# A change to a kernel

A Trainium2 kernel in raw Bass. Each change is traced through the code before it is run; then its result is given, and at the end why.

## The inputs

From the reference program:

~~~python
kernel_name = 'mk_prb_d1_jaxref_r8_60b734'
~~~

The reference program's inputs, by name, type and shape:

~~~text
L0_attn_hidden_states: float32 [1, 1024, 512]
L0_attn_q_a_w: float32 [512, 192]
L0_attn_q_a_norm_w: float32 [192]
L0_attn_q_b_w: float32 [192, 6144]
L0_attn_kv_a_w: float32 [512, 128]
L0_attn_kv_a_norm_w: float32 [64]
L0_attn_kv_b_w: float32 [64, 8192]
L0_attn_o_w: float32 [4096, 512]
L0_attn_idx_wq_w: float32 [512, 2048]
L0_attn_idx_wk_w: float32 [512, 128]
L0_attn_idx_weights_w: float32 [512, 16]
L0_ffn_router_w: float32 [8, 512]
L0_ffn_router_b: float32 [8]
L0_ffn_A: float32 [8, 16, 512]
L0_ffn_Bm: float32 [8, 512, 16]
~~~

## The kernel

This version passes the check below. Parts that the changes do not touch are left out, as marked.

~~~python
from contextlib import ExitStack
import numpy as np
import concourse.bass as bass
from concourse import mybir
F32 = mybir.dt.float32
F16 = mybir.dt.float16
ALU = mybir.AluOpType
ACT = mybir.ActivationFunctionType
AX = mybir.AxisListType
P = 128
S, HID = 1024, 512
NT = S // P
KT = HID // P
H, NOPE, ROPE, VD = 32, 128, 64, 128
NP = H // 2
QR, KVR = 192, 64
IH, ID, TOPK = 16, 128, 128
E, R = 8, 16
EPS = 1e-5
SCALING = 8.0 / R
C_Q, C_KV, C_IW, C_R, C_H = 0, QR, QR + KVR + ROPE, QR + KVR + ROPE + IH, QR + KVR + ROPE + IH + E
CW = C_H + E * R
NEG = -1e30
TAKEN = -3e38
HALF_TAKEN = -2e38
X_S, W_S, IQ_S, QL_S, WQ_S, Q_S, K_S = 64.0, 128.0, 32.0, 32.0, 64.0, 16.0, 16.0
# ... lines 27 to 33 stand in the diff
ARENA = 15040
def block_kernel(nc, x, wcat, wik, wiq, qbT, wkT, wvT, qpe, ow, bm, qnorm, kvnorm, rbias,
                 cosq, sinq, cosk, sink, ident_d, causal_d, out):
    with ExitStack() as ctx:
        def sb(name, shape, dt=F32):
            return ctx.enter_context(nc.sbuf_tensor(name, shape, dt))
        def sem(name):
            return ctx.enter_context(nc.semaphore(name))
        big = sb("big", [P, 2, NP, S], F16)
        iq = big[:, :, 0:IH, :]
        w1hi = sb("w1hi", [P, NP, 256], F16)
        w1lo = sb("w1lo", [P, NP, 256], F16)
        w2s = sb("w2s", [P, NP, 256], F16)
        TOFF = [P * t * (t + 1) // 2 for t in range(NT + 1)]
        bias = sb("bias", [P, TOFF[NT]])
        cq = sb("cq", [P, S])
        sq = sb("sq", [P, S])
        keyT = sb("keyT", [P, 2, 2, S], F16)
        val = sb("val", [P, 2, NT, KVR], F16)
        qlT = sb("qlT", [P, 4, S], F16)
        hwT = sb("hwT", [P, 2, S], F16)
        bmp = sb("bmp", [P, 2, HID], F16)
        ikT = sb("ikT", [P, 2, S], F16)
        ident = sb("ident", [P, P])
        causal = sb("causal", [P, P])
        m8 = sb("m8", [P, 3, 8])
        small = sb("small", [P, 512])
        arena = sb("arena", [P, ARENA])
        def view(at, n, dt=F32):
            words = n if dt == F32 else n // 2
            assert at + words <= ARENA
            v = arena[:, at:at + words]
            return v if dt == F32 else v.bitcast(dt)
        half0 = big[:, 0, :, :].rearrange("p a b -> p (a b)")
        half1 = big[:, 1, :, :].rearrange("p a b -> p (a b)")
        x_sb = half0[:, 0:2 * NT * HID].bitcast(F32).rearrange("p (t d) -> p t d", t=NT)
        xn = half0[:, 8192:8192 + 4 * HID].bitcast(F32).rearrange("p (u d) -> p u d", u=2)
        wc = half1[:, 0:2 * KT * CW].bitcast(F32).rearrange("p (k n) -> p k n", k=KT)
        wcp = half1[:, 2 * KT * CW:4 * KT * CW].rearrange("p (s k n) -> p s k n", s=2, k=KT)
        wk32 = half1[:, 4 * KT * CW:4 * KT * CW + 2 * KT * ID].bitcast(F32).rearrange("p (k n) -> p k n", k=KT)
        bm32 = half1[:, 4 * KT * CW + 2 * KT * ID:4 * KT * CW + 2 * KT * ID + 2 * HID].bitcast(F32)
        xnT = view(0, 2 * KT * S, F16).rearrange("p (s k q) -> p s k q", s=2, k=KT)
        proj = view(4096, NT * CW).rearrange("p (t n) -> p t n", t=NT)
        o = 4096 + NT * CW
        qn = w1hi[:].bitcast(F32).rearrange("p a b -> p (a b)").rearrange("p (t n) -> p t n", t=NT)
        relu_a = view(o, 2 * S).rearrange("p (u n) -> p u n", u=2)
        kc = view(o + 2048, NT * 192).rearrange("p (t n) -> p t n", t=NT)
        tmp = view(o + 2048 + 1536, NT * QR).rearrange("p (t n) -> p t n", t=NT)
        o += 2048 + 1536 + 1536
        sqd = kc[:, 0:4, :]
        wq32 = view(o, 2 * HID).rearrange("p (u k n) -> p u k n", u=2, k=KT)
        wqp = view(o + 1024, 4 * HID, F16).rearrange("p (u s k n) -> p u s k n", u=2, s=2, k=KT)
        wikp = keyT[:, 0, 0, :].rearrange("p (s k n) -> p s k n", s=2, k=KT)
        relu_b = view(o, 2 * S).rearrange("p (u n) -> p u n", u=2)
        src3 = (relu_b[:, 0, 0:CH], relu_b[:, 1, 0:CH], relu_b[:, 0, CH:S])
        vo32 = view(o, 2 * HID).rearrange("p (u n) -> p u n", u=2)
        qb_s = view(0, 2 * 512).rearrange("p (u h r) -> p u h r", u=2, h=2)
        wk_s = view(1024, 2 * 128).rearrange("p (u h r) -> p u h r", u=2, h=2)
# ... lines 92 to 98 stand in the diff
        rt = view(6144, S)
        pr = view(7168, 4 * S).rearrange("p (u k) -> p u k", u=4)
        pT = view(11264, 4 * S, F16).rearrange("p (u s k) -> p u s k", u=2, s=2)
        op = view(13312, NT * P).rearrange("p (k r) -> p k r", k=NT)
        lat32 = view(13312 + NT * P, CH)
        xr = view(0, 2 * HID).rearrange("p (u n) -> p u n", u=2)
        res = view(2 * HID, 2 * HID).rearrange("p (u n) -> p u n", u=2)
        wvo = []
        for w_ in (w1hi, w1lo, w2s):
            wvo += [w_[:].rearrange("p a b -> p (a b)")[:, 1024 * j:1024 * (j + 1)].rearrange("p (s n) -> p s n", s=2)
                    for j in range(4)]
        for w_ in (cq, sq):
            wvo += [w_[:].bitcast(F16)[:, 1024 * j:1024 * (j + 1)].rearrange("p (s n) -> p s n", s=2) for j in range(2)]
        wvo_d = nc.dram_tensor("wvo_parts", [NP, P, 2 * HID], F16, kind="Internal").ap()
        st = small[:, 0:NT * 6].rearrange("p (t n) -> p t n", t=NT)
        mv = small[:, 48:64].rearrange("p (t n) -> p t n", t=NT)
        ve = small[:, 64:72]
        sd = small[:, 72:80]
        rstd = small[:, 80:88]
        ssq = small[:, 88:104].rearrange("p (w t) -> p w t", w=2)
        sdn = small[:, 104:120].rearrange("p (w t) -> p w t", w=2)
        rsn = small[:, 120:136].rearrange("p (w t) -> p w t", w=2)
        gm = small[:, 136:144]
        gden = small[:, 144:152]
        grd = small[:, 152:160]
        gl = small[:, 160:224].rearrange("p (t e) -> p t e", t=NT)
        gmx = small[:, 224:288].rearrange("p (t e) -> p t e", t=NT)
        gw = small[:, 288:352].rearrange("p (t e) -> p t e", t=NT)
        rbs = small[:, 352:360]
        nmax = small[:, 360:364]
        rsum = small[:, 364:380].rearrange("p (h t) -> p h t", h=2)
        rinv = small[:, 380:388]
# ... lines 131 to 138 left out
        sk = ckv[:, 512:1024].bitcast(F32).rearrange("p (t j) -> p t j", t=NT)
        psS = [ctx.enter_context(nc.psum_tensor(f"psS{u}", [P, S], F32)) for u in range(2)]
        psT = [ctx.enter_context(nc.psum_tensor(f"psT{u}", [P, CH], F32)) for u in range(3)]
        psO = ctx.enter_context(nc.psum_tensor("psO", [P, CH], F32))
        tr_bank = [psT[2], psO]
        TR_JOBS, TR_FROM = 10, IH - 6
        def tr_jobs_after(n):
            j = 2 * (n - (TR_FROM + 1))
            return range(max(j, 0), j + 2)
        q0_bank = [psS[j // 2][:, (j % 2) * CH:(j % 2 + 1) * CH] for j in range(4)]
        ld_x = [sem(f"ld_x{c}") for c in range(3)]
        ld_wc = sem("ld_wc"); ld_id = sem("ld_id"); ld_c = sem("ld_c"); ld_cq = sem("ld_cq")
        wc_hi = sem("wc_hi"); wc_lo = sem("wc_lo")
        st_done = sem("st_done"); ve_done = sem("ve_done"); sd_done = sem("sd_done"); rs_done = sem("rs_done")
        xn_done = sem("xn_done"); xT_done = sem("xT_done"); xhi_done = sem("xhi_done"); xlo_done = sem("xlo_done")
        pj_mm = sem("pj_mm"); pj_done = sem("pj_done")
        wik_lo = sem("wik_lo")
        ik_mm = sem("ik_mm"); ik_hi = sem("ik_hi"); ik_lo = sem("ik_lo")
        ld_wq = [sem("ld_wq0"), sem("ld_wq1")]
        wq_sc = sem("wq_sc"); wq_hi = sem("wq_hi"); wq_lo = sem("wq_lo")
        iq_mm = sem("iq_mm"); iq_hi = sem("iq_hi"); iq_lo = sem("iq_lo")
        idx_init = sem("idx_init"); idx_mm = sem("idx_mm"); relu_done = sem("relu_done"); acc_done = sem("acc_done"); sum_done = sem("sum_done")
        tk_max = sem("tk_max"); tk_rep = sem("tk_rep"); mask_done = sem("mask_done")
        nrm = sem("nrm"); sq_done = sem("sq_done"); n_sqrt = sem("n_sqrt"); g_exp = sem("g_exp"); g_sub = sem("g_sub")
        tr_mm = sem("tr_mm"); tr_hi = sem("tr_hi"); tr_lo = sem("tr_lo"); v_hi = sem("v_hi"); v_lo = sem("v_lo")
        kc_done = sem("kc_done"); qn_done = sem("qn_done"); hw_done = sem("hw_done")
        ld_qw = [sem("ld_qw0"), sem("ld_qw1")]
        qw_mm = sem("qw_mm"); qw_hi = sem("qw_hi"); qw_lo = sem("qw_lo"); wt_done = sem("wt_done");
        s_mm = sem("s_mm"); max_done = sem("max_done"); exp_done = sem("exp_done")
        t_mm = sem("t_mm"); p_hi = sem("p_hi"); p_lo = sem("p_lo"); av_mm = sem("av_mm")
        ri_done = sem("ri_done"); o_done = sem("o_done")
# ... lines 170 to 176 stand in the diff
        fin_mm = sem("fin_mm"); fin_done = sem("fin_done"); stored = [sem("stored0"), sem("stored1")]
        stood = {}
        def wait_alone(eng, semaphore, value):
            if eng not in stood:
                stood[eng] = sem(f"stood{len(stood)}")
            eng.wait_ge(semaphore, value).then_inc(stood[eng], 1)
        block = ctx.enter_context(nc.Block())
        ds = bass.ds
        NB = [t + 1 for t in ORDER]
        NCH = [(b + 3) // 4 for b in NB]
        CUM = [sum(NCH[:k]) for k in range(9)]
        CPH = CUM[8]
        assert CPH % 2 == 0
        def chunks_before(head, k):
            return head * CPH + CUM[k]
        AHEAD = 3
        ROPE_AT = 8
        Q_AT, O_AT = {0: 0, 2: 1, 4: 2, 9: 3}, {5: 0, 8: 1}
        RING = []
        for s_ in range(16):
            RING += [("T", s_, c) for c in range(NCH[s_ % 8])]
            RING += [("Q", Q_AT[s_])] if s_ in Q_AT else []
            RING += [("O", O_AT[s_])] if s_ in O_AT else []
        RING_AT = {use: n for n, use in enumerate(RING)}
        USES = len(RING)
        VAR = "A"
        def at_step(n):
            while RING[n][0] != "T":
                n -= 1
            return RING[n][1]
        assert USES % 3 == 0
        def bank_of(*use):
            return psT[RING_AT[use] % 3]
# ... lines 210 to 212 left out
        def _(sp):
# ... lines 214 to 237 left out
            with sp.Fori(1, IH // 2) as i:
                load_iq(2 * i, 0, 0, False)
                load_iq(2 * i + 1, 1, 0, False)
            with sp.Fori(0, IH // 2) as i:
# ... lines 242 to 246 left out
                    wait_alone(sp, qw_lo, 4 * p - 4)
                sp.dma_start(qb_s[:, u], qbT[:, ds(2 * p, 2), :]).then_inc(ld_qw[u], 16)
                sp.dma_start(wk_s[:, u], wkT[:, ds(2 * p, 2), :]).then_inc(ld_qw[u], 16)
                sp.dma_start(pe_s[:, u].rearrange("p k (h r) -> p k h r", h=2),
                             qpe[:, :, ds(2 * p, 2), :]).then_inc(ld_qw[u], 16)
            load_qw(0, 0, True)
            load_qw(1, 1, True)
            with sp.Fori(1, NP // 2) as i:
                load_qw(2 * i, 0, False)
                load_qw(2 * i + 1, 1, False)
            def swap(p):
                wait_alone(sp, raw_done, 2 * p + 2)
                if not (isinstance(p, int) and p == 0):
                    wait_alone(sp, rot, 3 * p)
                sp.dma_start(swp[0:P:2, :], raw[1:P:2, :]).then_inc(sw_done, 16)
                sp.dma_start(swp[1:P:2, :], raw[0:P:2, :]).then_inc(sw_done, 16)
            ow_v = ow.rearrange("(h d) n -> d h n", d=P)
            def load_ow(p, u, first):
                if not first:
                    wait_alone(sp, vo_mm, p - (OW_DEEP - 1))
                sp.dma_start(ow_s[:, u], ow_v[:, ds(2 * p, 2), :]).then_inc(ld_ow[u], 16)
                sp.dma_start(wv_s[:, u], wvT[:, ds(2 * p, 2), :]).then_inc(ld_ow[u], 16)
            def store_vo(p, u):
                wait_alone(sp, vo_lo, p + 1)
                sp.dma_start(wvo_d[ds(p, 1)].rearrange("a p n -> (a p) n"),
                             vo_s[:, u].rearrange("p s n -> p (s n)")).then_inc(vo_st[u], 16)
            wait_alone(sp, sum_done, 2 * IH)
            wait_alone(sp, tr_mm, TR_JOBS)
            wait_alone(sp, v_lo, 1)
            for u in range(OW_DEEP):
                load_ow(u, u, True)
            swap(0)
# ... lines 279 to 291 stand in the diff
                             wvo_d[4 * j:4 * j + 4].rearrange("a p n -> p a n")).then_inc(ld_vo, 16)
            wait_alone(sp, rot, 3 * NP)
            for j, w_ in enumerate((cq, sq)):
                sp.dma_start(w_[:].bitcast(F16).rearrange("p (a n) -> p a n", a=2),
                             wvo_d[12 + 2 * j:14 + 2 * j].rearrange("a p n -> p a n")).then_inc(ld_vo, 16)
            wait_alone(sp, s_mm, 16 * NP)
            def rows(t, u, first):
                if not first:
                    wait_alone(sp, fin_done, t - 1)
                sp.dma_start(xr[:, u], x[ds(t * P, P), :]).then_inc(ld_xr[u], 16)
            def store(t, u):
                wait_alone(sp, fin_done, t + 1)
                sp.dma_start(out[ds(t * P, P), :], res[:, u]).then_inc(stored[u], 16)
            rows(0, 0, True)
            rows(1, 1, True)
            with sp.Fori(1, NT // 2) as i:
                store(2 * i - 2, 0)
                rows(2 * i, 0, False)
                store(2 * i - 1, 1)
                rows(2 * i + 1, 1, False)
            store(NT - 2, 0)
            store(NT - 1, 1)
            for u in range(2):
                wait_alone(sp, stored[u], 16 * NT // 2)
        @block.tensor
        def _(pe):
            mm = nc.tensor.matmul
            pe.wait_ge(ld_id, 16)
            def rows_T(t, u, first):
                pe.wait_ge(xn_done, t + 1)
                if not first:
                    pe.wait_ge(xlo_done, t - 1)
                for k in range(KT):
                    last = nc.tensor.transpose(psT[u][:, k * P:(k + 1) * P], xn[:, u, k * P:(k + 1) * P], ident[:])
                last.then_inc(xT_done, 1)
            def rows_proj(t, u, first):
# ... lines 328 to 331 left out
                for k in range(KT):
                    for a, b in ((0, 0), (0, 1), (1, 0)):
                        last = mm(psS[u][:, 0:CW], xnT[:, a, k, ds(t * P, P)], wcp[:, b, k, :],
# ... lines 335 to 343 left out
            with pe.Fori(1, NT // 2 - 1) as i:
# ... lines 345 to 358 left out
            for c in range(2):
                indexer(psT[c][:], wikp, c, ik_mm)
            def iq_head(q, u, c, first):
# ... lines 362 to 364 left out
                indexer(psT[u][:], wqp[:, u], c, iq_mm)
# ... lines 366 to 395 left out
            with pe.Fori(1, TR_FROM // 2) as i:
# ... lines 397 to 409 left out
            with pe.Fori(0, IH // 2 - 1) as i:
# ... lines 411 to 416 left out
            def qw_pair(p, u, first):
# ... lines 418 to 420 left out
                for h in range(2):
                    for k in range(2):
                        last = mm(psT[u][:, 128 * k + 64 * (1 - h):128 * k + 64 * (2 - h)],
# ... lines 424 to 432 left out
            with pe.Fori(1, IH // 2) as i:
# ... lines 434 to 438 left out
                mm(bank, w1hi[:, p, ws], qlT[:, 0, cs], start=True, stop=False)
                mm(bank, w1hi[:, p, ws], qlT[:, 1, cs], start=False, stop=False)
                mm(bank, w1lo[:, p, ws], qlT[:, 0, cs], start=False, stop=False)
                mm(bank, w2s[:, p, ws], qlT[:, 2, cs], start=False, stop=False)
                mm(bank, w2s[0:64, p, ws], qlT[0:64, 3, cs], start=False, stop=True).then_inc(qp_mm if j < 2 else qa_mm, 1)
            def scores(p, v, s, fresh):
                h, k = s // 8, s % 8
                t = ORDER[k]
                kw = P * (t + 1)
                if s == 0:
                    pe.wait_ge(q_rot, 2 * p + 2)
                    pe.wait_ge(qa_lo, 4 * p + 4)
                if not fresh:
                    pe.wait_ge(max_done, 16 * p + s - 1)
                for a, b in ((0, 0), (0, 1), (1, 0)):
                    for c in range(0, kw, CH):
                        w = min(CH, kw - c)
                        last = mm(psS[k % 2][:, c:c + w], Q[:, v, a, h, t * P:(t + 1) * P], keyT[:, b, h, c:c + w],
                                  start=(a, b) == (0, 0), stop=(a, b) == (1, 0))
                last.then_inc(s_mm, 1)
            pe.wait_ge(qw_lo, 4 * NP)
            pe.wait_ge(tr_lo, TR_JOBS)
            pe.wait_ge(relu_done, 7 * IH)
            for j in range(4):
                q_job(q0_bank[j], 0, j)
            def vo_pair(p, u, first):
                pe.wait_ge(ld_ow[u], 32 if first else 32 // OW_DEEP * (p - u) + 32)
                if not (first and u < 2):
                    pe.wait_ge(vo_hi, 2 * p - 2)
                for h in range(2):
                    last = mm(psT[u % 2][64 * h:64 * (h + 1), :], wv_s[:, u, h, :], ow_s[:, u, h, :], start=True, stop=True)
# ... lines 470 to 480 stand in the diff
                    m -= 3
                if m < 0 and first:
                    return
                if m < 0:
                    p, m = p - 1, m + USES
                what, at, *c = RING[m]
                if what == "T":
                    pe.wait_ge(p_lo, chunks_before(2 * p + at // 8, at % 8) + c[0] + 1)
                elif what == "O":
                    pe.wait_ge(ot_lo, 2 * p + at - 1)
                elif at in (0, 1):
                    pe.wait_ge(raw_done, 2 * p + at + 3)
                else:
                    pe.wait_ge(qa_hi, 6 * p + 3 * at + 3)
            def values(head, k):
                pe.wait_ge(p_lo, chunks_before(head, k + 1))
                if k == 0 and not (isinstance(head, int) and head == 0):
                    pe.wait_ge(o_done, head)
                dst = psO[:, k * KVR:(k + 1) * KVR]
                for j in range(NB[k]):
                    for n, (a, b) in enumerate(((0, 0), (0, 1), (1, 0))):
                        last = mm(dst, pT[:, k % 2, a, j * P:(j + 1) * P], val[:, b, j, :],
                                  start=j == 0 and n == 0, stop=j == NB[k] - 1 and n == 2)
                last.then_inc(av_mm, 1)
            def out_T(bank, p, c):
                pe.wait_ge(o_done, 2 * p + 2)
                for j in range(4):
                    last = nc.tensor.transpose(bank[:, j * P:(j + 1) * P], op[:, ORDER.index(4 * c + j), :], ident[:])
                last.then_inc(ot_mm, 1)
            def extras(p, s, first, last_pair):
                for n, (what, at, *c) in enumerate(RING):
                    if what == "Q" and at_step(n) == s and not last_pair:
                        wait_bank(p, n, first, last_pair)
                        q_job(psT[n % 3][:], p + 1, at)
                    elif what == "O" and at_step(n) == s and not first:
                        wait_bank(p, n, first, last_pair)
                        out_T(psT[n % 3], p - 1, at)
            def pair(p, v, first, last_pair):
                for s in range(16):
                    k = s % 8
                    pe.wait_ge(exp_done, 16 * p + s + 1)
                    for c in range(NCH[k]):
                        n = RING_AT[("T", s, c)]
                        wait_bank(p, n, first, last_pair)
                        for j in range(4 * c, min(4 * c + 4, NB[k])):
                            last = nc.tensor.transpose(psT[n % 3][:, (j % 4) * P:(j % 4 + 1) * P],
# ... lines 527 to 544 left out
            with pe.Fori(0, NP // 2 - 1) as i:
                pair(2 * i + 1, 1, False, False)
                pair(2 * i + 2, 0, False, False)
            pair(NP - 1, 1, False, True)
# ... lines 549 to 558 left out
            pe.wait_ge(ld_vo, 80)
            pe.wait_ge(max_done, 16 * NP)
            pe.wait_ge(ot_lo, 2 * NP - 2)
            products(0, 0, range(NP - 1))
            pe.wait_ge(p_lo, H * CPH)
            for c in range(2):
                out_T(psT[c], NP - 1, c)
            products(1, 1, range(NP - 1))
            pe.wait_ge(ot_lo, 2 * NP)
            for u in range(2):
                products(u, u, [NP - 1])
                experts(u, u)
            with pe.Fori(1, NT // 2) as i:
                for u in range(2):
                    pe.wait_ge(fin_done, 2 * i + (u - 1))
                    products(2 * i + u, u, range(NP))
                    experts(2 * i + u, u)
        @block.scalar
        def _(act):
            def copy(dst, src, scale):
                return nc.scalar.activation(dst, src, ACT.Copy, scale=scale)
            act.wait_ge(ve_done, 1)
            nc.scalar.activation(sd[:, 0:2], ve[:, 0:2], ACT.Sqrt).then_inc(sd_done, 1)
            def rows_hi(t, u):
                act.wait_ge(xT_done, t + 1)
                copy(xnT[:, 0, :, ds(t * P, P)], psT[u][:].rearrange("p (k q) -> p k q", k=KT), X_S).then_inc(xhi_done, 1)
            def rows_pj(t, u):
                act.wait_ge(pj_mm, t + 1)
                copy(proj[:, t, :], psS[u][:, 0:CW], 1.0 / (X_S * W_S)).then_inc(pj_done, 1)
# ... lines 588 to 601 left out
            copy(wcp[:, 0], wc, W_S).then_inc(wc_hi, 1)
# ... lines 603 to 610 left out
            with act.Fori(1, NT // 2 - 1) as i:
# ... lines 612 to 616 left out
            copy(wikp[:, 0], wk32, W_S).then_inc(wc_hi, 1)
            copy(bmp[:, 0, :], bm32, B_S).then_inc(wc_hi, 1)
            def weights(q, u, first):
                act.wait_ge(ld_wq[u], 16 if first else 8 * (q - u) + 16)
                copy(wqp[:, u, 0], wq32[:, u], W_S).then_inc(wq_hi, 1)
                copy(wq32[:, u], wq32[:, u], W_S).then_inc(wq_hi, 1)
# ... lines 623 to 636 left out
            for c in range(2):
                act.wait_ge(ik_mm, c + 1)
                copy(ikT[:, 0, c * CH:(c + 1) * CH], psT[c][:], sc).then_inc(ik_hi, 1)
            rsc = IH ** -0.5 * ID ** -0.5 / (IQ_S * IQ_S)
            def iq_hi_(n, q, u, c, last=False):
                act.wait_ge(iq_mm, q + 1)
                copy(iq[:, 0, n, c * CH:(c + 1) * CH], psT[u][:], sc).then_inc(iq_hi, 1)
# ... lines 644 to 661 left out
            with act.Fori(1, TR_FROM // 2) as i:
                for u in range(2):
                    first_relu(2 * i + u, u, False, False)
            def transposed(job):
# ... lines 666 to 668 left out
                copy(dst[:, (job % 2) * CH:(job % 2 + 1) * CH], tr_bank[job % 2][:], s).then_inc(tr_hi, 1)
# ... lines 670 to 674 left out
            copy(val[:, 0], kc[:, :, KVR:2 * KVR], K_S).then_inc(v_hi, 1)
# ... lines 676 to 686 left out
            with act.Fori(1, IH // 2 - 2) as i:
# ... lines 688 to 691 left out
            def third_relu(n, u, first):
# ... lines 693 to 697 left out
                act.wait_ge(qw_mm, n + 1)
                copy(w1hi[:, n, 0:128], pe_s[:, u, 0, :], WQ_S).then_inc(qw_hi, 1)
                copy(w2s[:, n, 0:128], pe_s[:, u, 1, :], WQ_S).then_inc(qw_hi, 1)
                copy(w1hi[:, n, 128:256], psT[u][:, 0:128], WQ_S).then_inc(qw_hi, 1)
                copy(w2s[:, n, 128:256], psT[u][:, 128:256], WQ_S).then_inc(qw_hi, 1)
            act.wait_ge(wq_lo, 2 * IH)
            act.wait_ge(iq_mm, 2 * IH)
            for u in range(2):
                third_relu(u, u, True)
            with act.Fori(1, IH // 2) as i:
                for u in range(2):
                    third_relu(2 * i + u, u, False)
            qs = 1.0 / (QL_S * WQ_S)
            def q_evac(bank, p, v, j):
                cs = slice((j % 2) * CH, (j % 2 + 1) * CH)
                if j < 2:
                    act.wait_ge(qp_mm, 2 * p + j + 1)
                    if j == 0 and not (isinstance(p, int) and p == 0):
                        act.wait_ge(rot, 3 * p)
                    copy(raw[:, cs], bank, qs * Q_S).then_inc(raw_done, 1)
                else:
                    act.wait_ge(qa_mm, 2 * p + j - 1)
                    copy(Q[64:128, v, 0, 0, cs], bank[64:128, :], qs * Q_S).then_inc(qa_hi, 1)
                    copy(Q[0:64, v, 0, 1, cs], bank[0:64, :], qs * Q_S).then_inc(qa_hi, 1)
                    if not (isinstance(p, int) and p == 0 and j == 2):
                        act.wait_ge(qa_lo, 4 * p + 2 * j - 4)
                    copy(lat32, bank, qs * Q_S).then_inc(qa_hi, 1)
            act.wait_ge(sum_done, 5 * IH)
            act.wait_ge(qw_lo, 4 * NP)
            for j in range(4):
                q_evac(q0_bank[j], 0, 0, j)
# ... lines 729 to 742 stand in the diff
                act.wait_ge(max_done, 16 * p + s + 1)
                nc.scalar.activation(pr[:, k % 4, 0:kw], pr[:, k % 4, 0:kw], ACT.Exp, bias=nmax[:, k % 4:k % 4 + 1],
                                     scale=-1.0, accum_out=rsum[:, h, k:k + 1]).then_inc(exp_done, 1)
            def p_hi_chunk(bank, p, s, c, fresh):
                h, k = s // 8, s % 8
                w = P * min(4, NB[k] - 4 * c)
                act.wait_ge(t_mm, chunks_before(2 * p + h, k) + c + 1)
                if c == 0 and not fresh:
                    act.wait_ge(av_mm, 16 * p + s - 1)
                copy(pT[:, k % 2, 0, c * CH:c * CH + w], bank[:, 0:w], PR_S).then_inc(p_hi, 1)
            def ot_evac(bank, p, c):
                act.wait_ge(ot_mm, 2 * p + c + 1)
                copy(big[:, 0, p, c * CH:(c + 1) * CH], bank[:], O_S / (PR_S * K_S)).then_inc(ot_hi, 1)
            def pair(p, v, first, last_pair):
                for n, (what, at, *c) in enumerate(RING):
                    if what == "T":
                        p_hi_chunk(psT[n % 3], p, at, c[0], first and at < 2)
                        if c[0] == NCH[at % 8] - 1:
                            if at + AHEAD - 1 < 16:
                                exp_step(p, at + AHEAD - 1)
                            elif not last_pair:
                                exp_step(p + 1, at + AHEAD - 17)
                    elif what == "Q" and not last_pair:
                        q_evac(psT[n % 3][:], p + 1, 1 - v, at)
                    elif what == "O" and not first:
# ... lines 768 to 775 stand in the diff
                pair(2 * i + 2, 0, False, False)
            pair(NP - 1, 1, False, True)
            for c in range(2):
                ot_evac(psT[c], NP - 1, c)
        @block.vector
        def _(dve):
            v = nc.vector
            count = {}
            def link(ins, s=nrm):
                count[s] = count.get(s, 0) + 1
                ins.then_inc(s, 1)
                dve.wait_ge(s, count[s])
            def low(dst, src, scale, hi):
                return v.scalar_tensor_tensor(out=dst, in0=src, scalar=scale, in1=hi, op0=ALU.mult, op1=ALU.subtract)
            def stats(c, a, b):
                dve.wait_ge(ld_x[c], 16)
                for t in range(a, b):
                    v.bn_stats(st[:, t, :], x_sb[:, t, :]).then_inc(st_done, 1)
                dve.wait_ge(st_done, a + b)
                for t in range(a, b):
                    v.bn_aggr(mv[:, t, :], st[:, t, :]).then_inc(st_done, 1)
                dve.wait_ge(st_done, 2 * b)
                v.tensor_scalar(ve[:, a:b], mv[:, a:b, 1], EPS, None, ALU.add).then_inc(ve_done, 1)
            def deviations(c, a, b):
                dve.wait_ge(sd_done, c + 1)
                v.reciprocal(rstd[:, a:b], sd[:, a:b]).then_inc(rs_done, 1)
                dve.wait_ge(rs_done, c + 1)
            def rows_n(t, u, first):
                if not first:
                    dve.wait_ge(xT_done, t - 1)
                v.tensor_scalar(xn[:, u, :], x_sb[:, t, :], mv[:, t, 0:1], rstd[:, ds(t, 1)],
                                ALU.subtract, ALU.mult).then_inc(xn_done, 1)
            def rows_lo(t, u):
                dve.wait_ge(xhi_done, t + 1)
                low(xnT[:, 1, :, ds(t * P, P)], psT[u][:].rearrange("p (k q) -> p k q", k=KT), X_S,
# ... lines 811 to 826 left out
            with dve.Fori(1, NT // 2 - 1) as i:
# ... lines 828 to 839 left out
            v.tensor_tensor(gl, gl, gm.unsqueeze(2).broadcast_to([P, NT, E]), ALU.subtract).then_inc(g_sub, 1)
# ... lines 841 to 845 left out
            for c in range(2):
                dve.wait_ge(ik_hi, c + 1)
                low(ikT[:, 1, c * CH:(c + 1) * CH], psT[c][:], sc, ikT[:, 0, c * CH:(c + 1) * CH]).then_inc(ik_lo, 1)
            dve.wait_ge(idx_init, 2)
            def iq_lo_(n, q, u, c):
                dve.wait_ge(iq_hi, q + 1)
                cs = slice(c * CH, (c + 1) * CH)
                low(iq[:, 1, n, cs], psT[u][:], sc, iq[:, 0, n, cs]).then_inc(iq_lo, 1)
# ... lines 854 to 882 left out
            with dve.Fori(1, TR_FROM // 2) as i:
# ... lines 884 to 923 left out
            with dve.Fori(1, IH // 2 - 1) as i:
# ... lines 925 to 931 left out
            def third(n, u, first):
# ... lines 933 to 940 left out
                low(w1lo[:, n, 128:256], psT[u][:, 0:128], WQ_S, w1hi[:, n, 128:256]).then_inc(qw_lo, 1)
                low(w2s[64:128, n, 128:256], psT[u][64:128, 128:256], WQ_S, w2s[64:128, n, 128:256]).then_inc(qw_lo, 1)
            for u in range(2):
                third(u, u, True)
            with dve.Fori(1, IH // 2) as i:
# ... lines 946 to 964 left out
            with dve.Fori(3, IH // 2) as i:
# ... lines 966 to 970 left out
            def row_max(p, s, fresh):
                k = s % 8
                t, kw = ORDER[k], P * NB[k]
# ... lines 974 to 989 left out
                dve.wait_ge(exp_done, 8 * (2 * p + h) + 8)
                v.reciprocal(rinv, rsum[:, h, :]).then_inc(ri_done, 1)
            def head_out(p, h):
                head = 2 * p + h
                dve.wait_ge(av_mm, 8 * head + 8)
                dve.wait_ge(ri_done, head + 1)
                if not (isinstance(p, int) and p == 0):
                    dve.wait_ge(ot_mm, 2 * p)
                v.tensor_tensor(op[:, :, h * KVR:(h + 1) * KVR], psO[:].rearrange("p (k r) -> p k r", k=NT),
                                rinv.unsqueeze(2).broadcast_to([P, NT, KVR]), ALU.mult).then_inc(o_done, 1)
            def ot_low(bank, p, c):
                dve.wait_ge(ot_hi, 2 * p + c + 1)
                low(big[:, 1, p, c * CH:(c + 1) * CH], bank[:], O_S / (PR_S * K_S),
                    big[:, 0, p, c * CH:(c + 1) * CH]).then_inc(ot_lo, 1)
            def pair(p, v_, first, last_pair):
                for n, (what, at, *c) in enumerate(RING):
                    if what == "T":
                        new_head = at % 8 == 0 and not (first and at == 0)
                        ended = (p if at else p - 1, 0 if at else 1)
                        if new_head and c[0] == 0:
                            head_inv(*ended)
                        p_low_chunk(psT[n % 3], p, at, c[0])
                        if new_head and c[0] == NCH[0] - 1:
                            head_out(*ended)
                        if c[0] == NCH[at % 8] - 1:
                            if at + AHEAD < 16:
                                row_max(p, at + AHEAD, first and at + AHEAD < 4)
                            elif not last_pair:
                                row_max(p + 1, at + AHEAD - 16, False)
                        if at == ROPE_AT and c[0] == NCH[at % 8] - 1 and not last_pair:
                            rope_hi(p + 1, 1 - v_)
                    elif what == "O" and not first:
                        ot_low(psT[n % 3], p - 1, at)
            for s in range(3):
                row_max(0, s, True)
            pair(0, 0, True, False)
            with dve.Fori(0, NP // 2 - 1) as i:
                pair(2 * i + 1, 1, False, False)
                pair(2 * i + 2, 0, False, False)
            pair(NP - 1, 1, False, True)
            head_inv(NP - 1, 1)
            head_out(NP - 1, 1)
            for c in range(2):
                ot_low(psT[c], NP - 1, c)
            def final(t, u, first):
                dve.wait_ge(fin_mm, t + 1)
                dve.wait_ge(ld_xr[u], 16 if first else 8 * (t - u) + 16)
                if not first:
                    dve.wait_ge(stored[u], 8 * (t - u))
                v.scalar_tensor_tensor(out=res[:, u], in0=psS[u][:, 0:CH], scalar=1.0 / OUT_S, in1=xr[:, u],
                                       op0=ALU.mult, op1=ALU.add).then_inc(fin_done, 1)
            final(0, 0, True)
            final(1, 1, True)
            with dve.Fori(1, NT // 2) as i:
                final(2 * i, 0, False)
                final(2 * i + 1, 1, False)
        @block.gpsimd
        def _(pool):
            g = nc.gpsimd
            g.memset(eps_t, EPS).then_inc(eps_ok, 1)
            g.memset(bias[:], 0.0).then_inc(idx_init, 1)
            pool.wait_ge(idx_init, 1)
            pool.wait_ge(ld_c, 16 * n_const)
            for t in range(NT):
                ins = g.tensor_copy(bias[:, TOFF[t + 1] - P:TOFF[t + 1]], causal[:])
            ins.then_inc(idx_init, 1)
            def wq_parts(q, u):
                pool.wait_ge(wq_hi, 2 * q + 2)
                g.tensor_tensor(wqp[:, u, 1], wq32[:, u], wqp[:, u, 0], ALU.subtract).then_inc(wq_lo, 1)
# ... lines 1059 to 1074 left out
            def key_rope():
# ... lines 1076 to 1079 left out
                for at in (0, 2 * KVR):
                    ko = kc[:, :, at:at + ROPE].rearrange("p t (j two) -> p t j two", two=2)
                    link(g.tensor_tensor(ko[:, :, :, 0], t4[:, :, 0], t4[:, :, 1], ALU.subtract))
# ... lines 1083 to 1104 left out
            with pool.Fori(3, IH // 2 + 1) as i:
# ... lines 1106 to 1121 left out
            with pool.Fori(1, IH // 2 - 2) as i:
# ... lines 1123 to 1128 left out
            def third_sums(n, first):
                for g_, t in enumerate(GROUPS[2]):
                    join(src3[g_], t, 3 * n + (2 * IH + g_), 0 if first else 3)
            third_sums(0, True)
            third_sums(1, False)
            with pool.Fori(1, IH // 2) as i:
                for u in range(2):
                    third_sums(2 * i + u, False)
            pool.wait_ge(ld_cq, 32)
            def rope_turn(p):
                pool.wait_ge(raw_done, 2 * p + 2)
                if not (isinstance(p, int) and p == 0):
                    pool.wait_ge(q_rot, 2 * p)
                g.tensor_tensor(rt, raw, cq[:], ALU.mult).then_inc(rot, 1)
                pool.wait_ge(sw_done, 32 * p + 32)
                g.tensor_tensor(swp, swp, sq[:], ALU.mult).then_inc(rot, 1)
                pool.wait_ge(rot, 3 * p + 2)
                g.tensor_tensor(rt, rt, swp, ALU.add).then_inc(rot, 1)
            def rope_low(p, v_):
                pool.wait_ge(rope_h, 2 * p + 1)
                g.tensor_tensor(Q[0:64, v_, 1, 0, :], rt[0:64, :], Q[0:64, v_, 0, 0, :], ALU.subtract).then_inc(q_rot, 1)
                pool.wait_ge(rope_h, 2 * p + 2)
                g.tensor_tensor(Q[64:128, v_, 1, 1, :], rt[64:128, :], Q[64:128, v_, 0, 1, :], ALU.subtract).then_inc(q_rot, 1)
                pool.wait_ge(q_rot, 2 * p + 2)
            def q_low(p, v_, j):
                cs = slice((j % 2) * CH, (j % 2 + 1) * CH)
                pool.wait_ge(qa_hi, 6 * p + 3 * j - 3)
                g.tensor_tensor(Q[64:128, v_, 1, 0, cs], lat32[64:128, :], Q[64:128, v_, 0, 0, cs], ALU.subtract).then_inc(qa_lo, 1)
                pool.wait_ge(qa_lo, 4 * p + 2 * j - 3)
                g.tensor_tensor(Q[0:64, v_, 1, 1, cs], lat32[0:64, :], Q[0:64, v_, 0, 1, cs], ALU.subtract).then_inc(qa_lo, 1)
                pool.wait_ge(qa_lo, 4 * p + 2 * j - 2)
            q_low(0, 0, 2)
# ... lines 1161 to 1177 stand in the diff
                q_low(p, v_, 2)
                rope_low(p, v_)
                q_low(p, v_, 3)
            rope(1, 1)
            with pool.Fori(1, NP // 2) as i:
                rope(2 * i, 0)
                rope(2 * i + 1, 1)
def kernel(**inputs):
    import concourse.bacc as _bacc
    from concourse.bass_utils import run_bass_kernel_spmd as _run
    def host(name):
        return np.asarray(inputs["L0_" + name])
    x = host("attn_hidden_states").reshape(S, HID)
    qb = host("attn_q_b_w").reshape(QR, H, NOPE + ROPE)
    kvb = host("attn_kv_b_w").reshape(KVR, H, NOPE + VD)
    twice = np.r_[0:QR, P:QR]
    freq = (np.float32(1.0) / np.float32(10000.0) ** (np.arange(0, ROPE, 2, dtype=np.float32) / np.float32(ROPE))).astype(np.float32)
    ang = np.arange(S, dtype=np.float32)[:, None] * freq[None, :]
    cos, sin = np.cos(ang).astype(np.float32), np.sin(ang).astype(np.float32)
    cos_rows = np.repeat(cos.T, 2, axis=0)
    sin_rows = np.repeat(sin.T, 2, axis=0) * np.tile(np.array([-1.0, 1.0], np.float32), ROPE // 2)[:, None]
    arrays = {
        "x": x,
        "wcat": np.concatenate([host("attn_q_a_w"), host("attn_kv_a_w"), host("attn_idx_weights_w"),
                                host("ffn_router_w").T, host("ffn_A").reshape(E * R, HID).T], axis=1),
        "wik": host("attn_idx_wk_w"),
        "wiq": host("attn_idx_wq_w"),
        "qbT": qb[twice, :, :NOPE].transpose(2, 1, 0),
        "wkT": kvb[:, :, :NOPE].transpose(2, 1, 0),
        "wvT": kvb[:, :, NOPE:].transpose(2, 1, 0),
        "qpe": qb[twice, :, NOPE:].reshape(2, P, H, ROPE).transpose(1, 0, 2, 3),
        "ow": host("attn_o_w"),
        "bm": host("ffn_Bm").transpose(0, 2, 1).reshape(E * R, HID),
# ... lines 1211 to 1225 left out
    result = nc.dram_tensor("out_0", (S, HID), F32, kind="ExternalOutput").ap()
    block_kernel(nc, *args, result)
    r = _run(nc, [given], core_ids=[0])
    return r.results[0]["out_0"].reshape(1, S, HID)
~~~

## The check

Each version is built for the chip and then run in the instruction-level simulator with its race detector on. The run must end, and the outputs must be finite and agree with the reference within bounds. A version can fail by a data race, a semaphore race, a deadlock, NaN or inf, wrong values, a read of memory that it has not written, or a refusal by the build. The simulator fills memory that was never written with NaN and refuses most reads of bytes that still belong to an earlier tile.

## Change 1, to the kernel above

~~~diff
--- before.py
+++ after.py
@@ -27,7 +27,7 @@
 PR_S, O_S, WVO_S, HW_S, B_S = 1024.0, 16.0, 256.0, 32.0, 128.0
 OUT_S = O_S * WVO_S
 assert HW_S * B_S == OUT_S
-ORDER = [7, 0, 6, 1, 5, 2, 4, 3]
+ORDER = [7, 1, 6, 0, 5, 2, 4, 3]
 GROUPS = [[7, 6], [5, 4], [3, 2, 1]]
 CH = 512
 OW_DEEP = 4
@@ -92,7 +92,7 @@
         pe_s = view(1280, 2 * 256).rearrange("p (u k n) -> p u k n", u=2, k=2)
         ow_s = view(4096 + NT * CW, OW_DEEP * 2 * HID).rearrange("p (u h n) -> p u h n", u=OW_DEEP, h=2)
         wv_s = view(4096 + NT * CW + OW_DEEP * 2 * HID, OW_DEEP * P).rearrange("p (u h r) -> p u h r", u=OW_DEEP, h=2)
-        vo_s = view(2304, 4 * HID, F16).rearrange("p (u s n) -> p u s n", u=2, s=2)
+        vo_s = view(2048, OW_DEEP * 2 * HID, F16).rearrange("p (u s n) -> p u s n", u=OW_DEEP, s=2)
         Q = view(0, 8 * S, F16).rearrange("p (v s h q) -> p v s h q", v=2, s=2, h=2)
         raw = view(4096, S)
         swp = view(4096 + S, S)
@@ -170,7 +170,7 @@
         ot_mm = sem("ot_mm"); ot_hi = sem("ot_hi"); ot_lo = sem("ot_lo")
         qp_mm = sem("qp_mm"); qa_mm = sem("qa_mm"); raw_done = sem("raw_done"); qa_hi = sem("qa_hi"); qa_lo = sem("qa_lo")
         sw_done = sem("sw_done"); rot = sem("rot"); q_rot = sem("q_rot"); rope_h = sem("rope_h")
-        ld_ow = [sem(f"ld_ow{u}") for u in range(OW_DEEP)]; vo_st = [sem("vo_st0"), sem("vo_st1")]; ld_vo = sem("ld_vo")
+        ld_ow = [sem(f"ld_ow{u}") for u in range(OW_DEEP)]; vo_st = [sem(f"vo_st{u}") for u in range(OW_DEEP)]; ld_vo = sem("ld_vo")
         rsn_done = sem("rsn_done"); pool_n = sem("pool_n"); eps_ok = sem("eps_ok"); gw_done = sem("gw_done")
         vo_mm = sem("vo_mm"); vo_hi = sem("vo_hi"); vo_lo = sem("vo_lo")
         ld_xr = [sem("ld_xr0"), sem("ld_xr1")]
@@ -279,13 +279,13 @@
             with sp.Fori(1, NP // OW_DEEP) as i:
                 for u in range(OW_DEEP):
                     load_ow(OW_DEEP * i + u, u, False)
-                    store_vo(OW_DEEP * i + (u - OW_DEEP), u % 2)
+                    store_vo(OW_DEEP * i + (u - OW_DEEP), u)
             for p in range(NP - OW_DEEP, NP):
-                store_vo(p, p % 2)
+                store_vo(p, p % OW_DEEP)
             with sp.Fori(1, NP) as p:
                 swap(p)
-            for u in range(2):
-                wait_alone(sp, vo_st[u], 16 * NP // 2)
+            for u in range(OW_DEEP):
+                wait_alone(sp, vo_st[u], 16 * NP // OW_DEEP)
             wait_alone(sp, qa_mm, 2 * NP)
             for j, w_ in enumerate((w1hi, w1lo, w2s)):
                 sp.dma_start(w_[:].rearrange("p (a b) n -> p a (b n)", b=4),
@@ -470,11 +470,13 @@
                 last.then_inc(vo_mm, 1)
             for u in range(OW_DEEP):
                 vo_pair(u, u, True)
-            with pe.Fori(1, NP // OW_DEEP) as i:
+            with pe.Fori(1, NP // OW_DEEP - 1) as i:
                 for u in range(OW_DEEP):
                     vo_pair(OW_DEEP * i + u, u, False)
             scores(0, 0, 0, True)
             scores(0, 0, 1, True)
+            for u in range(OW_DEEP):
+                vo_pair(NP - OW_DEEP + u, u, False)
             def wait_bank(p, n, first, last_pair):
                 m = n - 3
                 while m >= 0 and ((RING[m][0] == "O" and first) or (RING[m][0] == "Q" and last_pair)):
@@ -729,14 +731,16 @@
             def vo_hi_(p, u, first):
                 act.wait_ge(vo_mm, p + 1)
                 if not first:
-                    act.wait_ge(vo_st[u], 8 * (p - u))
-                copy(vo_s[:, u, 0, :], psT[u][:], WVO_S).then_inc(vo_hi, 1)
-                copy(vo32[:, u], psT[u][:], WVO_S).then_inc(vo_hi, 1)
-            for u in range(2):
+                    act.wait_ge(vo_st[u], 16 // OW_DEEP * (p - u))
+                copy(vo_s[:, u, 0, :], psT[u % 2][:], WVO_S).then_inc(vo_hi, 1)
+                if not (first and u < 2):
+                    act.wait_ge(vo_lo, p - 1)
+                copy(vo32[:, u % 2], psT[u % 2][:], WVO_S).then_inc(vo_hi, 1)
+            for u in range(OW_DEEP):
                 vo_hi_(u, u, True)
-            with act.Fori(1, NP // 2) as i:
-                for u in range(2):
-                    vo_hi_(2 * i + u, u, False)
+            with act.Fori(1, NP // OW_DEEP) as i:
+                for u in range(OW_DEEP):
+                    vo_hi_(OW_DEEP * i + u, u, False)
             def exp_step(p, s):
                 h, k = s // 8, s % 8
                 kw = P * NB[k]
@@ -768,8 +772,8 @@
                         ot_evac(psT[n % 3], p - 1, at)
             exp_step(0, 0)
             exp_step(0, 1)
-            for u in range(2):
-                act.wait_ge(vo_st[u], 16 * NP // 2)
+            for u in range(OW_DEEP):
+                act.wait_ge(vo_st[u], 16 * NP // OW_DEEP)
             pair(0, 0, True, False)
             with act.Fori(0, NP // 2 - 1) as i:
                 pair(2 * i + 1, 1, False, False)
@@ -1161,17 +1165,15 @@
             q_low(0, 0, 3)
             def vo_low(p, u):
                 pool.wait_ge(vo_hi, 2 * p + 2)
-                g.tensor_tensor(vo_s[:, u, 1, :], vo32[:, u], vo_s[:, u, 0, :], ALU.subtract).then_inc(vo_lo, 1)
-            vo_low(0, 0)
-            vo_low(1, 1)
+                g.tensor_tensor(vo_s[:, u, 1, :], vo32[:, u % 2], vo_s[:, u, 0, :], ALU.subtract).then_inc(vo_lo, 1)
             rope_turn(0)
-            for p in range(2, 6):
-                vo_low(p, p % 2)
-            pool.wait_ge(vo_lo, 6)
+            for p in range(OW_DEEP):
+                vo_low(p, p)
+            pool.wait_ge(vo_lo, OW_DEEP)
             rope_low(0, 0)
-            with pool.Fori(3, NP // 2) as i:
-                for u in range(2):
-                    vo_low(2 * i + u, u)
+            with pool.Fori(1, NP // OW_DEEP) as i:
+                for u in range(OW_DEEP):
+                    vo_low(OW_DEEP * i + u, u)
             def rope(p, v_):
                 rope_turn(p)
                 pool.wait_ge(rot, 3 * p + 3)
~~~

### Trace

1. The hunks in order.
 - ORDER: positions 1 and 3 swap (t=0 and t=1).
 - `vo_s`: from 1024 words at 2304 to 2048 words at 2048, four slots.
 - `vo_st`: from two semaphores to `OW_DEEP` = 4.
 - SP: `store_vo` takes slot p % 4, and the end wait covers four semaphores.
 - PE: the `vo_pair` loop ends at p=11; `scores(0,0,0)` and `scores(0,0,1)` follow, then `vo_pair` 12 to 15.
 - ACT: `vo_hi_` uses four `vo_s` slots, two `vo32` slots and a new wait on `vo_lo`; the final `vo_st` waits become four.
 - Pool: `rope_turn(0)` now precedes every `vo_low`; four `vo_low` precede `rope_low(0, 0)`; the loop covers p=4 to 15.

2. ORDER. NB was [8,1,7,2,6,3,5,4] and becomes [8,2,7,1,6,3,5,4]. NCH is [2,1,2,1,2,1,2,1] both times, so CUM, CPH=12 and RING do not move. `op` is read by `ORDER.index(4 * c + j)`, which follows the swap. Does the second `row_max` find the t=1 bias finished? The mask lines on the vector engine are left out, so this stays open and carries no weight.

3. `vo_s` space. 4·2·HID = 4096 F16 elements are 2048 words, so it covers 2048 to 4096. `raw` begins at 4096. `qb_s`, `wk_s` and `pe_s` cover 0 to 1024, 1024 to 1280 and 1280 to 1792. `Q` has 2048 words per v, so `vo_s` lies exactly on `Q[:, 1]`, and `Q[:, 0]` (0 to 2048) is free of it. The first ACT writer of `Q[:, 1]` is `q_evac(..., 1, 1, ...)` inside `pair(0, ...)`, after ACT has waited for 64 on each of the four `vo_st`. `rope_hi(1, 1)` needs pair 1's `raw`, also produced after that wait. This closes.

4. `vo_st` counts. Slot u receives stores p=u, u+4, u+8, u+12, each +16. ACT at p=4+u waits 4·4=16, at p=8+u 32, at p=12+u 48; the end is 16·16//4=64. A second store on one slot needs `vo_lo` of p+4, which needs `vo_hi_(p+4)`, which waited for the first store. So one store per semaphore is in flight, as the Trainium skill's DMA page asks for when two transfers could otherwise fill one count. This closes.

5. `vo32` reuse. `vo_hi_(p)` writes `vo32[:, p % 2]` after `act.wait_ge(vo_lo, p - 1)`. That count is reached when `vo_low(p-2)` has finished, the last reader of the slot. At p=2 the wait is 1, at p=3 it is 2, at p=15 it is 14. This closes.

6. Can the new Pool order stop? `vo_hi_(2)` waits for `vo_lo` 1, which follows `rope_turn(0)`. That needs `raw_done` 2 (ACT's `q_evac`, earlier) and `sw_done` 32 (`swap(0)`, issued by SP before any `store_vo`). PE at p=11 waits `vo_hi` 20, so `vo_hi_(9)`, so `vo_lo` 8, so `rope_low(0, 0)`, which needs `rope_h` 2 from the vector engine. The line of `rope_hi(0, 0)` is left out, but it has to come before any score in either version, and nothing printed makes it wait on one. `load_ow(15)` waits `vo_mm` 12, which `vo_pair(11)` gives, and `load_ow(12)` waits 9. PE then meets `scores(0,0,0)`: `q_rot` 2 comes from `rope_low(0, 0)` and `qa_lo` 4 from `q_low(0, 0, 3)`, both ahead of Pool's later work. No cycle appears.

7. Banks of the moved scores. `scores` writes `psS[0]` and `psS[1]`; `vo_pair` writes `psT[0]` and `psT[1]`. The `q0_bank` readers of `psS` are covered by `qa_lo` 4 and `q_rot` 2. The first softmax transposes into `psT` wait `exp_done` 1, and ACT issues `exp_step(0, 0)` only after all sixteen `vo_hi_`, each of which waits for its `vo_mm`. What of ACT's last reads of `psT` themselves? The exp follows them on ACT's queue, which the Trainium skill calls strict FIFO; this does not decide the outcome.

8. What does an earlier score release? The vector engine runs `row_max(0, s, True)` for s=0, 1, 2. It must produce `pr[:, k % 4, 0:kw]`, because ACT's `exp_step` waits `max_done` and then reads `pr` with `scale=-1.0`; no other printed line fills it. So its writes to `pr` follow `s_mm` 1 for s=0 and `s_mm` 2 for s=1.
 Addresses: CW = 192+64+64+16+8+128 = 472, and NT·CW = 3776. `ow_s` starts at 4096+3776 = 7872 and takes 4·1024 words, to 11968. Slot 0 is 7872 to 8896. `pr` is `view(7168, 4 * S)`, 7168 to 11264. `pr[:, 0, 0:1024]` is 7168 to 8192, so words 7872 to 8192 are the first 320 columns of `ow_s[:, 0, 0, :]`. `pr[:, 1, 0:256]` with t=1 is 8192 to 8448, also inside slot 0.

9. Who still uses slot 0 of `ow_s`? Pair 12 does: `load_ow(12, 0)` writes it and `vo_pair(12, 0, False)` reads it through `mm(psT[u % 2]..., wv_s[:, u, h, :], ow_s[:, u, h, :], ...)`. In the changed PE stream that read comes after both scores. `s_mm` 1 is raised by `last.then_inc(s_mm, 1)` of the first score, before `scores(0, 0, 1)` and before `vo_pair(12)`. In the earlier stream every `vo_pair` preceded the first score, so `s_mm` 1 also said that all reads of `ow_s` were over, since matmuls complete in program order by the Trainium skill's TensorE page. That cover is gone for pairs 12 to 15.

10. Does another printed wait hold the vector engine back? `max_done` and `exp_done` come after the write. ACT's order (all `vo_hi_`, then exp) protects the exp and `pT`, not the first `row_max`. `vo_pair(12)` waits on `ld_ow[0]` 128 and `vo_hi` 22, neither tied to the vector engine's `row_max`. The body of `row_max`, lines 974 to 989, is left out, so a wait there on `vo_mm` cannot be excluded; the passing order had no need of one, and the diff adds none. The load of pair 12 is not ordered with the write of `pr` either: PE waits for that load only after the scores, so the DMA into slot 0 may also cross it.

11. The other slots. s=2 would write `pr[:, 2, 0:896]`, 9216 to 10112, on slots 1 and 2, but the third score is not among the two moved ones. `pT` (11264 to 13312) is written by ACT after all `vo_hi_`. So the fault is limited to slot 0, pair 12.

12. Weighing. Slots, counts, the `vo32` guard and the Pool order close, and no deadlock is found. The vector engine's write of `pr` for steps 0 and 1 against pair 12's load and read of `ow_s[:, 0]` is ordered by no printed line, and the bytes overlap by 320 and 256 words. If undetected it would corrupt pair 12's products or the first softmax rows, but with the detector on, the race is met first. The forecast is a data race, short of certainty because the `row_max` body is not printed.

Verdict before the run: it fails with a data race (chance of passing: 12 in 100).

### Result

The version failed with a data race.

~~~text
RaceCondition: Single-core race (core 0)
WRITE(arena) without proper synchronization with prior op READ(arena) which is PE instruction #1222, but this WRITE is only synchronized with PE instructions through #1218.
Prior Instruction I-1544 :  PE Matmult wait:S[vo_hi]>=22 out=[dt.float32@psT0_set:[[512, 64], [1, 512]]] in=[dt.float32@arena_set+7872:[[15040, 128], [1, 512]], dt.float32@arena_set+11968:[[15040, 128], [1, 64]]] start_tensor_calc=True stop_tensor_calc=True tile_size=(128, 64) tile_position=(0, 0) 
Current Instruction I-6609 : DVE TENSOR_TENSOR_REDUCE_ADD_MIN out=[dt.float32@arena_set+7168:[[15040, 128], [1, 1024]], dt.float32@small_set+360:[[512, 128], [1, 1]]] in=[dt.float32@psS0_set:[[1024, 128], [1, 1024]], dt.float32@bias_set+3584:[[4608, 128], [1, 1024]], 300000000000000000000000000000000000000, -0.00028190931112774694] isa_opcode=174 verify=True op_name=TENSOR_TENSOR_REDUCE_ADD_MIN rd1_en=True subdim=0 shape=CustomDveShape.TTSS imm2=0.0 row=1 perf_max=0 stateful=False 
~~~

## Trying a fix

Steps 8 to 10 found this fault. The prior instruction is pair 12's first product: `vo_hi` 22, reading `arena` from 7872. The DVE instruction of `row_max(0, 0, True)` writes `pr[:, 0]` at 7168, 1024 words, synchronized with PE only through #1218, before #1222. A repair can order the vector engine after `vo_pair(12)`. `vo_mm` 13 does so and leaves the moved scores in place.

~~~diff
--- before.py
+++ after.py
@@ -1025,4 +1025,5 @@
                     elif what == "O" and not first:
                         ot_low(psT[n % 3], p - 1, at)
+            dve.wait_ge(vo_mm, NP - OW_DEEP + 1)
             for s in range(3):
                 row_max(0, s, True)
~~~

Pair 12 is the last user of slot 0, and `vo_mm` 13 covers its read and, through PE's `ld_ow[0]` wait, its load. The maxima of steps 0 and 1 end at word 8448, below slot 1 at 8896; step 2 needs a score issued after pair 15. No printed line makes pair 12 wait on these maxima, so a deadlock is unlikely. The order of the t=1 mask against step 1 remains the main unprinted risk. Chance of passing: 84 in 100.

The patched version passed the check.

The run confirms that `vo_mm` 13 closes the race and that neither a deadlock nor a fault over the t=1 mask follows in the simulator; the patched version was not run on a chip. The patch cures the fault: it waits for pair 12, the last user of slot 0, and not for pairs 13 to 15. It gives up the overlap of the first two maxima with pair 12's products and keeps the moved scores.

## Why change 1 failed

The deciding rule, from the message, is that a write needs synchronization with the earlier read of the same bytes. In the passing kernel every `vo_pair` preceded the first score on PE, so the `s_mm` count that released `row_max` also covered those reads. The change kept the count and moved pair 12's reads behind it. The vector engine's wait on `s_mm` itself is in left-out lines; the message shows its effect, since the write is synchronized with PE only through #1218, short of pair 12's first product.

A chip is exposed too: its engines run in parallel and are ordered only through semaphores, and no printed semaphore orders this pair. The failing version was not run on a chip, so wrong products there were not observed.

The trace in hindsight. Steps 8 to 10 decided it, and their numbers recount correctly. Step 8 inferred the `pr` write and step 10 the missing wait from a left-out `row_max` body; the message confirms both for s=0. Step 10's second suspicion, pair 12's load crossing `pr`, is not named by the message; in the patched version the `vo_mm` wait covers it, since PE waits for that load before pair 12's products. Step 2's open doubt about the t=1 bias, and step 6's left-out `rope_hi` line, are settled for the simulator only: the patched version keeps that ORDER and Pool order and passes.

To carry over. When work on one engine is moved ahead of older work on it, list the reads and writes its semaphore used to cover, and compare the addresses that the released engine touches with those that the delayed work still reads or writes.
